# A change to a kernel

A Trainium2 kernel in raw Bass. Each change is traced through the code before it is run; then its result is given, and at the end why.

## The inputs

The reference program's inputs, by name, type and shape:

~~~text
x: float32 [128, 64, 384]
adj: float32 [128, 64, 64]
L0_gnn_Wl: float32 [2, 384, 384]
L0_gnn_bl: float32 [2, 384]
L0_gnn_Ws: float32 [2, 384, 384]
L0_gnn_bs: float32 [2, 384]
L0_gnn_Wr: float32 [2, 384, 384]
L0_gnn_br: float32 [2, 384]
L0_gnn_ln_w: float32 [2, 384]
L0_gnn_ln_b: float32 [2, 384]
L1_gnn_W_left: float32 [384, 384]
L1_gnn_b_left: float32 [384]
L1_gnn_W_self: float32 [384, 384]
L1_gnn_b_self: float32 [384]
L1_gnn_W_right: float32 [384, 384]
L1_gnn_b_right: float32 [384]
L1_gnn_gamma: float32 [384]
L1_gnn_beta: float32 [384]
~~~

## The kernel

This version passes the check below. Parts that the changes do not touch are left out, as marked.

~~~python
import concourse.bass as bass
from concourse import mybir
from contextlib import ExitStack
F32 = mybir.dt.float32
F32R = mybir.dt.float32r
ALU = mybir.AluOpType
ACT = mybir.ActivationFunctionType
AX = mybir.AxisListType
P = 128
NODES = 64
D = 384
CH = D // P
DX = D + 2
TILES = 64
PAIRS = TILES // 2
PHASES = 3
STEPS = PHASES * PAIRS
SCALE = float(D) ** -0.5
LN_EPS = 1e-5
GNN_EPS = 1e-12
GUARD = 1e-10
WARM_UP = 3
HI, LO = 0, 1
LEFT, RIGHT, SELF = 0, 1, 2
ROW_GAMMA, ROW_BETA, ROW_LEFT, ROW_RIGHT, ROW_SELF = range(5)
PIECES = 3 * CH
Q = 32
QUARTERS = P // Q
RUN = 2 * CH * Q
PASSES = ((HI, HI), (HI, LO), (LO, HI))
HALVES = (slice(0, NODES), slice(NODES, P))
class Step:
    def __init__(self, phase, half, parity):
        self.half, self.parity = half, parity
        self.n = 2 * half + parity
        self.phase = self.n // PAIRS if isinstance(half, int) else phase
        self.g = self.n - PAIRS * self.phase
        self.bounded = self.phase != 1
        self.normal = self.n - (PAIRS if self.phase == 2 else 0)
    def before_bounded(self):
        return self.normal if self.bounded else PAIRS
    def ahead(self, k):
        parity = self.parity + k
        return Step(self.phase, self.half + parity // 2, parity % 2)
    def exists(self):
        return not isinstance(self.n, int) or 0 <= self.n < STEPS
    def tile(self, k):
        return 2 * self.n + k
    def slot(self, k):
        return bass.ds(2 * self.g + k, 1)
def at_least(eng, sem, value):
    if not isinstance(value, int) or value > 0:
        eng.wait_ge(sem, value)
PIECES_IN = {1: 2, PAIRS - 4: 1, PAIRS - 3: 2, PAIRS - 2: 2, PAIRS - 1: 2}
def pieces_of(s):
    if not isinstance(s.n, int) or s.phase + 1 == PHASES or s.g not in PIECES_IN:
        return []
    first = sum(count for g, count in PIECES_IN.items() if g < s.g)
    return [(s.phase + 1, first + i) for i in range(PIECES_IN[s.g])]
def walk(eng, body):
    for phase in range(PHASES):
        first, last = phase * PAIRS // 2, (phase + 1) * PAIRS // 2 - 1
        body(Step(phase, first, 0))
        body(Step(phase, first, 1))
        with eng.Fori(first + 1, last - 1) as half:
            body(Step(phase, half, 0))
            body(Step(phase, half, 1))
        for half in (last - 1, last):
            body(Step(phase, half, 0))
            body(Step(phase, half, 1))
def adj_gnn_program(nc, x, adj, weights, vectors, identity, triangles, out):
    x_pairs = x.rearrange("(g k p) d -> g p k d", k=2, p=P)
    out_pairs = out.rearrange("(g k p) d -> g p k d", k=2, p=P)
    squares = nc.dram_tensor("squares", (2, P, QUARTERS, RUN), F32, kind="Internal").ap()
    ctx = ExitStack()
    with ctx:
        def sb(name, shape, dt=F32):
            return ctx.enter_context(nc.sbuf_tensor(name, shape, dt))
        def bank(name):
            return ctx.enter_context(nc.psum_tensor(name, [P, 512], F32))
        def sem(name):
            return ctx.enter_context(nc.semaphore(name))
# ... lines 83 to 86 left out
        ident_r = sb("ident_r", [P, P], F32R)
        tri = sb("tri", [P, 5, NODES])
        nodes = sb("nodes", [P, 2 * D])
        turned = sb("turned", [P, QUARTERS, RUN])
        node_t = sb("node_t", [P, 2, 2, CH, 2, P], F32R)
        side_parts = sb("side_parts", [P, 2, 2, DX], F32R)
        score = sb("score", [P, 2, NODES])
        edge = sb("edge", [P, 2, NODES])
        cross = sb("cross", [P, 2, P], F32R)
        own_edge = sb("own_edge", [P, 2, NODES])
        edge_block = sb("edge_block", [P, 2, 2, P])
        attn_t = sb("attn_t", [P, 2, 2, 2, P], F32R)
        adj_in = sb("adj_in", [P, 2, NODES])
        context = sb("context", [P, 2, D])
        row_max = sb("row_max", [P, 2], F32R)
        max_bias = sb("max_bias", [P, 2])
        max_diag = sb("max_diag", [P, 2, NODES], F32R)
        same_graph = sb("same_graph", [P, P], F32R)
        total = sb("total", [P, 2, 2])
# ... lines 106 to 119 left out
        ident = ident_r[:, :].bitcast(F32)
        first_raw = rows[:, TILES - PIECES:TILES]
        side_bank = [[bank("left_bank0"), bank("left_bank1")], [bank("right_bank0"), bank("right_bank1")]]
        context_bank = [bank("context_bank0"), bank("context_bank1")]
        score_bank = bank("score_bank")
        edge_bank = bank("edge_bank")
        first_bank = [edge_bank, score_bank]
        max_rows = edge_bank[:, 0:2 * NODES].rearrange("p (k i) -> p k i", k=2)
        score_copy = cross[:, :, 0:NODES]
        scores4 = score_bank[:, :].rearrange("p (k a j) -> p k a j", k=2, a=2)
        source = nodes[:, :].rearrange("p (k d) -> p k d", k=2)
        source_blocks = nodes[:, :].rearrange("p (n q y) -> p q n y", q=QUARTERS, y=Q)
        moved = nodes[:, :].rearrange("p (a e) -> p a e", a=QUARTERS)
        moved_rows = nodes[:, :].rearrange("p (a n r) -> p n a r", a=QUARTERS, r=Q)
        identity_in = sem("identity_in")
        triangles_in = sem("triangles_in")
        piece_in = [sem("piece_in0"), sem("piece_in1")]
        bias_rows_in = [sem("bias_rows_in0"), sem("bias_rows_in1")]
        norm_rows_in = [sem("norm_rows_in0"), sem("norm_rows_in1")]
# ... lines 139 to 157 left out
        squares_out = sem("squares_out")
        nodes_in = sem("nodes_in")
        first_moved = sem("first_moved")
        first_rounded = sem("first_rounded")
        node_hi = sem("node_hi")
        node_lo = sem("node_lo")
        scored = sem("scored")
        cross_copied = sem("cross_copied")
        cross_turned = sem("cross_turned")
        score_summed = sem("score_summed")
        max_done = sem("max_done")
        max_placed = sem("max_placed")
        max_bias_done = sem("max_bias_done")
        max_spread = sem("max_spread")
        total_done = sem("total_done")
        shift_done = sem("shift_done")
        exp_done = sem("exp_done")
        edge_done = sem("edge_done")
        own_done = sem("own_done")
# ... lines 177 to 198 left out
        def vector_row(phase, v, extra=0):
            return vector_rows[:, phase % 2, v * D:(v + 1) * D + extra]
        def node_rows(s, part):
            return node_t[:, s.parity, :, :, part].rearrange("p k c (a r) -> p (k c) a r", r=Q)
        def piece_part(phase, i, part):
            return weight[:, phase % 2, i // CH, i % CH, part]
        block = ctx.enter_context(nc.Block())
        @block.sync
        def _(sp):
            def load_x(s):
                at_least(sp, in_stats_done, 2 * s.n - 2)
                sp.dma_start(rows[:, bass.ds(2 * s.g, 2), :],
                             x_pairs[bass.ds(s.g, 1)].rearrange("g p k d -> p (g k) d")).then_inc(x_in[s.parity], 16)
            def load_residual(s):
                at_least(sp, post_done, s.tile(0) - 2)
                sp.dma_start(rows[:, bass.ds(2 * s.g, 2), :],
                             x_pairs[bass.ds(s.g, 1)].rearrange("g p k d -> p (g k) d")).then_inc(residual_in[s.parity], 16)
            def load_adj(s):
                at_least(sp, edge_done, s.n)
                sp.dma_start(adj_in[:, :, :], adj[:, bass.ds(2 * s.g, 2), :]).then_inc(adj_arrived, 16)
            def load_piece(phase, i):
                n = (phase - 1) * PIECES + i
                at_least(sp, piece_lo, n - 1)
                sp.dma_start(piece[:, n % 2], weights[phase, i]).then_inc(piece_in[n % 2], 16)
            def load_bias_rows(phase):
                if phase > 1:
                    for side in (LEFT, RIGHT):
                        sp.wait_ge(side_seeded[side], 2 * PAIRS * (phase - 1))
                    sp.wait_ge(self_seeded, 2 * PAIRS * (phase - 1))
                sp.dma_start(vector_rows[:, phase % 2, ROW_LEFT * D:(ROW_SELF + 1) * D].rearrange("p (v d) -> p v d", d=D),
                             vectors[phase, ROW_LEFT:ROW_SELF + 1].partition_broadcast(P)).then_inc(bias_rows_in[phase % 2], 16)
            def load_norm_rows(phase):
                if phase > 1:
                    sp.wait_ge(post_done, 2 * PAIRS * (phase - 1))
                sp.dma_start(vector_rows[:, phase % 2, ROW_GAMMA * D:(ROW_BETA + 1) * D].rearrange("p (v d) -> p v d", d=D),
                             vectors[phase, ROW_GAMMA:ROW_BETA + 1].partition_broadcast(P)).then_inc(norm_rows_in[phase % 2], 16)
            def store(s):
                at_least(sp, post_done, s.tile(2))
                sp.dma_start(out_pairs[bass.ds(s.g, 1)].rearrange("g p k d -> p (g k) d"), rows[:, bass.ds(2 * s.g, 2), :])\
                  .then_inc(out_written[s.parity], 16)
            def write_squares(s):
                sp.dma_start(squares[s.parity], turned[:, :, :]).then_inc(squares_out, 16)
            def read_squares(s):
                for q in range(QUARTERS):
                    sp.dma_start(moved[q * Q:(q + 1) * Q], squares[s.parity].rearrange("(a y) q e -> q y a e", y=Q)[q])\
                      .then_inc(nodes_in, 16)
            def body(s):
                prev, nxt, after, third, fourth = s.ahead(-1), s.ahead(1), s.ahead(2), s.ahead(3), s.ahead(4)
                if fourth.exists() and fourth.phase == 0:
                    load_x(fourth)
                if nxt.exists():
                    load_adj(nxt)
                for phase, i in pieces_of(s):
                    load_piece(phase, i)
                if s.phase == 1:
                    load_residual(s)
                if isinstance(s.n, int) and s.g == PAIRS - 3 and s.phase + 1 < PHASES:
                    load_bias_rows(s.phase + 1)
                    load_norm_rows(s.phase + 1)
                if third.exists():
                    sp.wait_ge(nodes_turned, third.n - 1)
                elif after.exists():
                    sp.wait_ge(node_lo, after.n)
                    sp.wait_ge(squares_out, 16 * (after.n - 1))
                if after.exists():
                    read_squares(after)
                if third.exists():
                    write_squares(third)
                if prev.exists() and prev.phase == 2:
                    store(prev)
            def load_first(w):
                sp.dma_start(first_raw[:, w * CH:(w + 1) * CH], weights[0, w * CH:(w + 1) * CH].rearrange("c p e -> p c e"))\
                  .then_inc(first_in[w], 16)
            def load_first_bias(w):
                sp.dma_start(vector_row(0, ROW_LEFT + w), vectors[0, ROW_LEFT + w].partition_broadcast(P)).then_inc(first_bias_in[w], 16)
# ... lines 274 to 290 left out
            for k in range(2):
                sp.wait_ge(post_done, final.tile(k) + 1)
                sp.dma_start(out_pairs[final.g, :, k], rows[:, 2 * final.g + k]).then_inc(out_written[final.parity], 16)
            sp.wait_ge(out_written[0], 16 * PAIRS // 2)
            sp.wait_ge(out_written[1], 16 * (PAIRS // 2 + 1))
        @block.tensor
        def _(pe):
            def transpose_first(s):
                at_least(pe, score_summed, 2 * s.n)
                for k in range(2):
                    pe.wait_ge(source_ready, s.tile(k) + 1)
                    for c in range(CH):
                        mm = nc.tensor.transpose(first_bank[k][:, c * P:(c + 1) * P], source[:, k, c * P:(c + 1) * P], ident)
                    mm.then_inc(first_moved, 1)
            def scores(s):
                pe.wait_ge(node_hi, s.n + 1)
                pe.wait_ge(node_lo, s.n + 1)
                at_least(pe, score_summed, 2 * s.n)
                for k in range(2):
                    for c in range(CH):
                        t = node_t[:, s.parity, k, c].rearrange("p a r -> p (a r)")
                        mm = nc.tensor.matmul(score_bank[:, k * 256:(k + 1) * 256], t[:, 0:P], t,
                                              start=(k == 0 and c == 0), stop=(c == CH - 1), skip_group_check=True)
                mm.then_inc(scored, 1)
            def turn_cross(s):
                pe.wait_ge(cross_copied, s.n + 1)
                for k in range(2):
                    mm = nc.tensor.matmul(score_bank[:, k * 256:k * 256 + P], cross[:, k], ident_r[:, :],
                                          start=False, stop=True, skip_group_check=True)
                mm.then_inc(cross_turned, 1)
            def spread_max(s):
                pe.wait_ge(max_placed, s.n + 1 - PAIRS)
                nc.tensor.matmul(edge_bank[:, 0:2 * NODES], same_graph[:, :], max_diag[:, :, :].rearrange("p k i -> p (k i)"),
                                 start=True, stop=True).then_inc(max_spread, 1)
            def project(s, k, w, bank, done, within=None):
                for c in range(CH):
                    if c == CH - 1 and within is not None:
                        within()
                    for a, b in PASSES:
                        mm = nc.tensor.matmul(bank[:, 0:D], node_t[:, s.parity, k, c, a], weight[:, s.phase % 2, w, c, b],
                                              start=False, stop=(c, a) == (CH - 1, LO), skip_group_check=True)
                        if (c, a) == (CH - 1, LO):
                            mm.then_inc(done, 1)
            def weights_split(s, k, w):
                if isinstance(s.n, int) and s.g == 0 and k == 0:
                    if s.phase == 0:
                        pe.wait_ge(first_lo[w], CH)
                    else:
                        pe.wait_ge(piece_lo, (s.phase - 1) * PIECES + (w + 1) * CH)
            def project_side(s, k, side, within=None):
                pe.wait_ge(node_hi, s.n + 1)
                pe.wait_ge(node_lo, s.n + 1)
                pe.wait_ge(side_seeded[side], s.tile(k) + 1)
                weights_split(s, k, side)
                project(s, k, side, side_bank[side][k], side_product[side], within=within)
            def project_self(s, k):
                pe.wait_ge(self_seeded, s.tile(k) + 1)
                weights_split(s, k, SELF)
                project(s, k, SELF, context_bank[k], self_product)
            def weigh(s, k):
                pe.wait_ge(attn_hi, s.n + 1)
                pe.wait_ge(attn_lo, s.n + 1)
                pe.wait_ge(self_scaled, s.tile(k) + 1)
                for side in (RIGHT, LEFT):
                    pe.wait_ge(side_hi[side], s.tile(k) + 1)
                    pe.wait_ge(side_lo[side], s.tile(k) + 1)
                    for a, b in PASSES:
                        mm = nc.tensor.matmul(context_bank[k][:, 0:DX], attn_t[:, a, k, 1 - side], side_parts[:, side, b],
                                              start=False, stop=(side == LEFT and a == LO), skip_group_check=True)
                mm.then_inc(context_product, 1)
            def body(s):
                prev, nxt = s.ahead(-1), s.ahead(1)
                project_side(s, 0, RIGHT)
                if prev.exists():
                    weigh(prev, 1)
                project_side(s, 0, LEFT)
                if isinstance(s.n, int) and s.n == 0:
                    transpose_first(nxt)
                project_self(s, 0)
                if nxt.exists():
                    scores(nxt)
                project_side(s, 1, RIGHT)
                if nxt.exists():
                    turn_cross(nxt)
                weigh(s, 0)
                project_side(s, 1, LEFT, within=(lambda: spread_max(nxt)) if nxt.exists() and not nxt.bounded else None)
                project_self(s, 1)
            def open_bank(bank):
                return nc.tensor.matmul(bank[:, :], edge_block[:, 0, 0],
                                        edge_block[:, :, :, :].rearrange("p k u r -> p (k u r)"), start=True, stop=True)
            pe.wait_ge(consts_set, 1)
            for k in range(2):
                open_bank(side_bank[RIGHT][k])
                open_bank(side_bank[LEFT][k])
                mm = open_bank(context_bank[k])
            mm.then_inc(banks_open, 1)
            pe.wait_ge(ident_rounded, 1)
            start = Step(0, 0, 0)
            transpose_first(start)
            scores(start)
            open_bank(edge_bank)
            turn_cross(start)
            walk(pe, body)
            weigh(Step(2, STEPS // 2 - 1, 1), 1)
        @block.scalar
        def _(act):
            def fill_source(s, k):
                if isinstance(s.n, int) and s.n in (1, 2):
                    act.wait_ge(first_moved, 2 * s.n)
                elif isinstance(s.n, int) and s.n == 3:
                    act.wait_ge(nodes_turned, 1)
                elif not isinstance(s.n, int) or s.n > 3:
                    act.wait_ge(node_lo, s.n - 1)
                if s.phase == 1:
                    nc.scalar.activation(source[:, k:k + 1], rows[:, s.slot(k)], ACT.Relu).then_inc(source_ready, 1)
                else:
                    act.wait_ge(in_shift_done, s.normal + 1)
                    nc.scalar.activation(source[:, k:k + 1], rows[:, s.slot(k)], ACT.Relu, bias=in_shift[:, k:k + 1],
                                         scale=in_rstd[:, k:k + 1]).then_inc(source_ready, 1)
            def split_nodes(s):
                act.wait_ge(nodes_in, 16 * QUARTERS * (s.n - 1))
                nc.scalar.activation(node_rows(s, HI), moved_rows, ACT.Copy).then_inc(node_hi, 1)
            def split_first_nodes(s):
                for k in range(2):
                    act.wait_ge(first_moved, s.tile(k) + 1)
                    nc.scalar.activation(node_t[:, s.parity, k, :, HI], first_bank[k][:, 0:D].rearrange("p (c r) -> p c r", c=CH), ACT.Copy)\
                      .then_inc(first_rounded if k == 0 else node_hi, 1)
            def copy_cross(s):
                act.wait_ge(scored, s.n + 1)
                at_least(act, score_summed, 2 * s.n)
                nc.scalar.activation(cross[:, :, :], scores4[:, :, 1, :], ACT.Copy).then_inc(cross_copied, 1)
            def totals(s):
                act.wait_ge(max_bias_done, s.n + 1 - PAIRS)
                act.wait_ge(den_done, s.tile(0) - 2)
                for k in range(2):
                    nc.scalar.activation(score_copy[:, k], score[:, k], ACT.Exp, bias=max_bias[:, k:k + 1], scale=SCALE,
                                         accum_out=total[:, s.parity, k:k + 1]).then_inc(total_done, 1)
            def exponentials(s):
                if not s.bounded:
                    act.wait_ge(shift_done, s.n + 1 - PAIRS)
                    nc.scalar.activation(score[:, :, :], score[:, :, :], ACT.Exp, scale=SCALE).then_inc(exp_done, 2)
                    return
                act.wait_ge(score_summed, 2 * s.n + 2)
                at_least(act, den_done, s.tile(0) - 2)
                for k in range(2):
                    nc.scalar.activation(score[:, k], score[:, k], ACT.Exp, scale=SCALE,
                                         accum_out=total[:, s.parity, k:k + 1]).then_inc(exp_done, 1)
            def split_edges(s):
                act.wait_ge(blocks_placed, s.n + 1)
                at_least(act, context_product, s.tile(0))
                nc.scalar.activation(attn_t[:, HI].rearrange("p k u r -> p (k u r)"), edge_block[:, :, :, :].rearrange("p k u r -> p (k u r)"),
                                     ACT.Copy).then_inc(attn_hi, 1)
            def bias_row_here(s, k, w):
                if isinstance(s.n, int) and s.g == 0 and k == 0:
                    act.wait_ge(first_bias_in[w] if s.phase == 0 else bias_rows_in[s.phase % 2], 16)
            def seed_side(s, k, side):
                bias_row_here(s, k, side)
                at_least(act, side_lo[side], s.tile(k) - 1)
                nc.scalar.activation(side_bank[side][k][:, 0:D], vector_row(s.phase, ROW_LEFT + side), ACT.Copy)\
                  .then_inc(side_seeded[side], 1)
            def split_side(s, k, side):
                act.wait_ge(side_product[side], s.tile(k) + 1)
                at_least(act, context_product, s.tile(k))
                nc.scalar.activation(side_parts[:, side, HI, 0:D], side_bank[side][k][:, 0:D], ACT.Copy).then_inc(side_hi[side], 1)
            def seed_self(s, k):
                bias_row_here(s, k, SELF)
                at_least(act, centred, s.tile(k) - 1)
                nc.scalar.activation(context_bank[k][:, 0:DX], vector_row(s.phase, ROW_SELF, 2), ACT.Copy)\
                  .then_inc(self_seeded, 1)
            def scale_self(s, k):
                act.wait_ge(self_product, s.tile(k) + 1)
                act.wait_ge(diag_done, s.n + 1)
                nc.scalar.activation(context_bank[k][:, 0:DX], context_bank[k][:, 0:DX], ACT.Identity,
                                     scale=diag[:, s.parity, k:k + 1]).then_inc(self_scaled, 1)
            def split_piece(phase, i):
                n = (phase - 1) * PIECES + i
                act.wait_ge(piece_in[n % 2], 16 * (n // 2 + 1))
                nc.scalar.activation(piece_part(phase, i, HI), piece[:, n % 2], ACT.Copy).then_inc(piece_hi, 1)
            def split_first(w):
                act.wait_ge(first_in[w], 16)
                for i in range(w * CH, (w + 1) * CH):
                    nc.scalar.activation(piece_part(0, i, HI), first_raw[:, i], ACT.Copy).then_inc(first_hi[w], 1)
            def first_step(s):
                nxt, second, third = s.ahead(1), s.ahead(2), s.ahead(3)
                split_side(s, 0, RIGHT)
                seed_self(s, 0)
                split_first_nodes(nxt)
                split_side(s, 0, LEFT)
                split_edges(s)
                seed_side(s, 1, RIGHT)
                scale_self(s, 0)
                copy_cross(nxt)
                seed_side(s, 1, LEFT)
                fill_source(second, 0)
                fill_source(second, 1)
                split_side(s, 1, RIGHT)
                seed_self(s, 1)
                exponentials(nxt)
                seed_side(nxt, 0, RIGHT)
                fill_source(third, 0)
                fill_source(third, 1)
                split_side(s, 1, LEFT)
                seed_side(nxt, 0, LEFT)
                scale_self(s, 1)
            def body(s):
                if isinstance(s.n, int) and s.n == 0:
                    return first_step(s)
                nxt, third = s.ahead(1), s.ahead(3)
                pieces = pieces_of(s)
                if nxt.exists():
                    split_nodes(nxt)
                split_side(s, 0, RIGHT)
                seed_self(s, 0)
                if third.exists():
                    fill_source(third, 0)
                    fill_source(third, 1)
                if s.bounded:
                    split_edges(s)
                split_side(s, 0, LEFT)
                if not s.bounded:
                    split_edges(s)
                seed_side(s, 1, RIGHT)
                scale_self(s, 0)
                if nxt.exists():
                    copy_cross(nxt)
                seed_side(s, 1, LEFT)
                if len(pieces) > 0:
                    split_piece(*pieces[0])
                split_side(s, 1, RIGHT)
                seed_self(s, 1)
                if nxt.exists() and nxt.bounded:
                    exponentials(nxt)
                if nxt.exists() and not nxt.bounded:
                    totals(nxt)
                if nxt.exists():
                    seed_side(nxt, 0, RIGHT)
                split_side(s, 1, LEFT)
                if nxt.exists() and not nxt.bounded:
                    exponentials(nxt)
                if len(pieces) > 1:
                    split_piece(*pieces[1])
                if nxt.exists():
                    seed_side(nxt, 0, LEFT)
                scale_self(s, 1)
            act.wait_ge(identity_in, 16)
            nc.scalar.activation(ident_r[:, :], context[:, 0, 0:P], ACT.Copy).then_inc(ident_rounded, 1)
            start = Step(0, 0, 0)
            fill_source(start, 0)
# ... lines 539 to 545 left out
            split_first(LEFT)
            fill_source(start.ahead(1), 0)
            fill_source(start.ahead(1), 1)
            exponentials(start)
            split_first(SELF)
            walk(act, body)
        @block.vector
        def _(dve):
            def input_stats(s, k):
                if s.phase == 0:
                    dve.wait_ge(x_in[s.parity], 16 * (s.half + 1))
                at_least(dve, in_rstd_done, s.normal)
                nc.vector.bn_stats(in_stats[:, k], rows[:, s.slot(k)]).then_inc(in_stats_raw, 1)
            def gather_input(s, k):
                dve.wait_ge(in_stats_raw, 2 * s.normal + k + 1)
                nc.vector.memset(gate[:, k:k + 1], 0.0)
                nc.vector.bn_aggr(in_moments[:, k], in_stats[:, k]).then_inc(in_stats_done, 1)
            def input_shift(s):
                dve.wait_ge(in_rstd_done, s.normal + 1)
                at_least(dve, source_ready, s.tile(0))
                nc.vector.scalar_tensor_tensor(in_shift[:, :], in_moments[:, :, 0], -1.0, in_rstd[:, :],
                                               ALU.mult, ALU.mult).then_inc(in_shift_done, 1)
            def turn_nodes(s):
                dve.wait_ge(source_ready, s.tile(2))
                at_least(dve, squares_out, 16 * (s.n - 2))
                nc.vector.transpose(turned[:, :, :], source_blocks).then_inc(nodes_turned, 1)
            def split_nodes(s):
                dve.wait_ge(node_hi, s.n + 1)
                nc.vector.tensor_tensor(node_rows(s, LO), moved_rows, node_rows(s, HI).bitcast(F32), ALU.subtract).then_inc(node_lo, 1)
            def split_first_nodes(s):
                for k in range(2):
                    if k == 0:
                        dve.wait_ge(first_rounded, s.n + 1)
                    else:
                        dve.wait_ge(node_hi, s.n + 1)
                    mm = nc.vector.tensor_tensor(node_t[:, s.parity, k, :, LO],
                                                 first_bank[k][:, 0:D].rearrange("p (c r) -> p c r", c=CH),
                                                 node_t[:, s.parity, k, :, HI].bitcast(F32), ALU.subtract)
                mm.then_inc(node_lo, 1)
            def sum_scores(s):
                dve.wait_ge(cross_turned, s.n + 1)
                for h, half in enumerate(HALVES):
                    nc.vector.tensor_tensor(score[half], scores4[half, :, 0, h * NODES:(h + 1) * NODES],
                                            cross[half, :, h * NODES:(h + 1) * NODES].bitcast(F32),
                                            ALU.add).then_inc(score_summed, 1)
            def row_maximum(s):
                dve.wait_ge(score_summed, 2 * s.n + 2)
                nc.vector.tensor_reduce(row_max[:, :], score[:, :, :], op=ALU.max, axis=AX.X).then_inc(max_done, 1)
            def place_max(s):
                dve.wait_ge(max_done, s.n + 1 - PAIRS)
                nc.vector.tensor_tensor(max_diag[:, :, :], tri[:, 4:5, :].to_broadcast([P, 2, NODES]),
                                        row_max[:, :].bitcast(F32).unsqueeze(2).to_broadcast([P, 2, NODES]), ALU.mult).then_inc(max_placed, 1)
                nc.vector.scalar_tensor_tensor(max_bias[:, :], row_max[:, :].bitcast(F32), 2 * SCALE, minus_half[:, :],
                                               ALU.mult, ALU.mult).then_inc(max_bias_done, 1)
            def shift_scores(s):
                dve.wait_ge(max_spread, s.n + 1 - PAIRS)
                dve.wait_ge(total_done, 2 * (s.n + 1 - PAIRS))
                nc.vector.tensor_tensor(score[:, :, :], score[:, :, :], max_rows, ALU.subtract).then_inc(shift_done, 1)
            def mask_edges(s):
                dve.wait_ge(exp_done, 2 * s.n + 2)
                dve.wait_ge(adj_arrived, 16 * (s.n + 1))
                at_least(dve, blocks_placed, s.n)
                at_least(dve, own_done, s.n)
                nc.vector.tensor_tensor(edge[:, :, :], score[:, :, :], adj_in[:, :, :], ALU.mult).then_inc(edge_done, 1)
            def denominator(s, k):
                dve.wait_ge(context_product, s.tile(k) + 1)
                dve.wait_ge(exp_done, 2 * s.n + 2)
                at_least(dve, den_sq_done, s.n)
                nc.vector.scalar_tensor_tensor(den[:, k:k + 1], total[:, s.parity, k:k + 1], GUARD, context_bank[k][:, D:D + 1],
                                               ALU.mult, ALU.add).then_inc(den_done, 1)
            def diagonal(s):
                dve.wait_ge(own_done, s.n + 1)
                nc.vector.tensor_reduce(diag[:, s.parity], own_edge[:, :, :], op=ALU.add, axis=AX.X).then_inc(diag_done, 1)
            def squared_denominator(s):
                dve.wait_ge(den_done, s.tile(2))
                at_least(dve, spread_done, s.n)
                nc.vector.tensor_tensor(den_sq[:, :], den[:, :], den[:, :], ALU.mult).then_inc(den_sq_done, 1)
            def split_first(w):
                for i in range(CH):
                    dve.wait_ge(first_hi[w], i + 1)
                    nc.vector.tensor_tensor(piece_part(0, w * CH + i, LO), first_raw[:, w * CH + i],
                                            piece_part(0, w * CH + i, HI).bitcast(F32), ALU.subtract).then_inc(first_lo[w], 1)
            def split_edges(s):
                dve.wait_ge(attn_hi, s.n + 1)
                nc.vector.tensor_tensor(attn_t[:, LO].rearrange("p k u r -> p (k u r)"),
                                        edge_block[:, :, :, :].rearrange("p k u r -> p (k u r)"),
                                        attn_t[:, HI].rearrange("p k u r -> p (k u r)").bitcast(F32),
                                        ALU.subtract).then_inc(attn_lo, 1)
            def split_side(s, k, side):
                dve.wait_ge(side_hi[side], s.tile(k) + 1)
                nc.vector.tensor_tensor(side_parts[:, side, LO, 0:D], side_bank[side][k][:, 0:D],
                                        side_parts[:, side, HI, 0:D].bitcast(F32), ALU.subtract).then_inc(side_lo[side], 1)
            def context_stats(s, k):
                dve.wait_ge(context_product, s.tile(k) + 1)
                nc.vector.bn_stats(stats[:, k], context_bank[k][:, 0:D]).then_inc(stats_done, 1)
            def gather_moments(s, k):
                dve.wait_ge(stats_done, s.tile(k) + 1)
                nc.vector.memset(gate[:, 2 + k:3 + k], 0.0)
                nc.vector.bn_aggr(moments[:, k], stats[:, k]).then_inc(moments_done, 1)
            def spreads(s):
                dve.wait_ge(moments_done, s.tile(2))
                dve.wait_ge(den_sq_done, s.n + 1)
                nc.vector.scalar_tensor_tensor(spread[:, :], den_sq[:, :], GNN_EPS, moments[:, :, 1],
                                               ALU.mult, ALU.add).then_inc(spread_done, 1)
            def centre(s, k):
                if isinstance(s.n, int) and s.g == 0:
                    dve.wait_ge(norm_rows_in[s.phase % 2], 16 * (s.phase // 2 + 1))
                dve.wait_ge(moments_done, s.tile(k) + 1)
                at_least(dve, post_done, s.tile(k) - 1)
                nc.vector.scalar_tensor_tensor(context[:, k], context_bank[k][:, 0:D], moments[:, k, 0:1],
                                               vector_row(s.phase, ROW_GAMMA),
                                               ALU.subtract, ALU.mult).then_inc(centred, 1)
            def norm(s, k):
                dve.wait_ge(rstd_done, s.n + 1)
                dve.wait_ge(centred, s.tile(k) + 1)
                to, done = (rows[:, s.slot(k)], post_done) if s.phase == 0 else (context[:, k:k + 1], normed)
                nc.vector.scalar_tensor_tensor(to, context[:, k:k + 1], rstd[:, k:k + 1],
                                               vector_row(s.phase, ROW_BETA).unsqueeze(1),
                                               ALU.mult, ALU.add).then_inc(done, 1)
            def residual(s, k):
                dve.wait_ge(normed, s.tile(k) + 1 - 2 * PAIRS)
                if s.phase == 1:
                    dve.wait_ge(residual_in[s.parity], 16 * (s.half + 1 - PAIRS // 2))
                nc.vector.scalar_tensor_tensor(rows[:, s.slot(k)], context[:, k:k + 1], 0.0, rows[:, s.slot(k)], ALU.max, ALU.add).then_inc(post_done, 1)
            def gather_stats(s):
                for k in range(2):
                    input_stats(s, k)
                    gather_input(s, k)
            def first_step(s):
                nxt, second, third, fourth = s.ahead(1), s.ahead(2), s.ahead(3), s.ahead(4)
                diagonal(s)
                split_first_nodes(nxt)
                split_side(s, 0, RIGHT)
                gather_stats(second)
                split_side(s, 0, LEFT)
                split_edges(s)
                input_shift(second)
                sum_scores(nxt)
                turn_nodes(second)
                split_side(s, 1, RIGHT)
                gather_stats(third)
                context_stats(s, 0)
                denominator(s, 0)
                mask_edges(nxt)
                input_shift(third)
                gather_moments(s, 0)
                turn_nodes(third)
                centre(s, 0)
                split_side(s, 1, LEFT)
                gather_stats(fourth)
                input_shift(fourth)
            def body(s):
                if isinstance(s.n, int) and s.n == 0:
                    return first_step(s)
                prev, nxt, third, fourth = s.ahead(-1), s.ahead(1), s.ahead(3), s.ahead(4)
                diagonal(s)
                if nxt.exists():
                    split_nodes(nxt)
                if prev.exists():
                    context_stats(prev, 1)
                    denominator(prev, 1)
                split_side(s, 0, RIGHT)
                if prev.exists():
                    gather_moments(prev, 1)
                    squared_denominator(prev)
                    spreads(prev)
                if third.exists():
                    turn_nodes(third)
                split_side(s, 0, LEFT)
                split_edges(s)
                if prev.exists():
                    centre(prev, 1)
                if fourth.exists() and fourth.bounded:
                    input_stats(fourth, 0)
                    input_stats(fourth, 1)
                if prev.exists():
                    norm(prev, 0)
                if nxt.exists():
                    sum_scores(nxt)
                if nxt.exists() and not nxt.bounded:
                    row_maximum(nxt)
                    place_max(nxt)
                if fourth.exists() and fourth.bounded:
                    gather_input(fourth, 0)
                    gather_input(fourth, 1)
                if prev.exists() and prev.phase > 0:
                    residual(prev, 0)
                split_side(s, 1, RIGHT)
                if prev.exists():
                    norm(prev, 1)
                context_stats(s, 0)
                denominator(s, 0)
                if nxt.exists() and nxt.bounded:
                    mask_edges(nxt)
                gather_moments(s, 0)
                if fourth.exists() and fourth.bounded:
                    input_shift(fourth)
                if nxt.exists() and not nxt.bounded:
                    shift_scores(nxt)
                if prev.exists() and prev.phase > 0:
                    residual(prev, 1)
                centre(s, 0)
                if nxt.exists() and not nxt.bounded:
                    mask_edges(nxt)
                split_side(s, 1, LEFT)
            start = Step(0, 0, 0)
            nc.vector.memset(edge_block[:, :, :, :], 0.0)
            for h, half in enumerate(HALVES):
                nc.vector.memset(same_graph[half, half].bitcast(F32), 1.0)
                nc.vector.memset(same_graph[half, HALVES[1 - h]].bitcast(F32), 0.0)
            nc.vector.memset(side_parts[:, :, HI, D:D + 1].bitcast(F32), 1.0)
            nc.vector.memset(side_parts[:, :, LO, D:D + 1].bitcast(F32), 0.0)
# ... lines 758 to 760 left out
            nc.vector.memset(minus_half[:, :], -0.5)
            nc.vector.memset(ln_eps[:, :], LN_EPS).then_inc(consts_set, 1)
            gather_stats(start)
            input_shift(start)
            gather_stats(start.ahead(1))
            split_first_nodes(start)
            input_shift(start.ahead(1))
            split_first(RIGHT)
            split_first(LEFT)
            sum_scores(start)
            mask_edges(start)
            split_first(SELF)
            walk(dve, body)
            final = Step(2, STEPS // 2 - 1, 1)
            context_stats(final, 1)
            denominator(final, 1)
            gather_moments(final, 1)
            squared_denominator(final)
            spreads(final)
            centre(final, 1)
            for k in range(2):
                norm(final, k)
                residual(final, k)
        @block.gpsimd
        def _(pool):
            def input_rstd(s):
                pool.wait_ge(in_stats_done, 2 * s.normal + 2)
                at_least(pool, source_ready, s.tile(0))
                nc.gpsimd.tensor_tensor(in_spread[:, :], in_moments[:, :, 1], ln_eps[:, :], ALU.add).then_inc(in_spread_done, 1)
                pool.wait_ge(in_spread_done, s.normal + 1)
                nc.gpsimd.tensor_tensor(in_rstd[:, :], in_spread[:, :], minus_half[:, :], ALU.pow).then_inc(in_rstd_done, 1)
            def output_rstd(s):
                pool.wait_ge(spread_done, s.n + 1)
                nc.gpsimd.tensor_tensor(rstd[:, :], spread[:, :], minus_half[:, :], ALU.pow).then_inc(rstd_done, 1)
            def place_edges(s):
                pool.wait_ge(edge_done, s.n + 1)
                at_least(pool, diag_done, s.n)
                nc.gpsimd.tensor_tensor(own_edge[:, :, :], edge[:, :, :], tri[:, 4:5, :].to_broadcast([P, 2, NODES]), ALU.mult)\
                  .then_inc(own_done, 1)
                at_least(pool, attn_lo, s.n)
                nc.gpsimd.tensor_tensor(edge_block[:, :, :, :].rearrange("p k u (h j) -> p k (u h) j", h=2),
                                        edge[:, :, :].unsqueeze(2).to_broadcast([P, 2, 4, NODES]),
                                        tri[:, 0:4, :].unsqueeze(1).to_broadcast([P, 2, 4, NODES]), ALU.mult).then_inc(blocks_placed, 1)
            def split_piece(phase, i):
                n = (phase - 1) * PIECES + i
                pool.wait_ge(piece_hi, n + 1)
                nc.gpsimd.tensor_tensor(piece_part(phase, i, LO), piece[:, n % 2], piece_part(phase, i, HI).bitcast(F32),
                                        ALU.subtract).then_inc(piece_lo, 1)
            def first_step(s):
                input_rstd(s.ahead(2))
                input_rstd(s.ahead(3))
                place_edges(s.ahead(1))
                input_rstd(s.ahead(4))
            def body(s):
                if isinstance(s.n, int) and s.n == 0:
                    return first_step(s)
                prev, nxt, fourth = s.ahead(-1), s.ahead(1), s.ahead(4)
                pieces = pieces_of(s)
                if prev.exists():
                    output_rstd(prev)
                if fourth.exists() and fourth.bounded:
                    input_rstd(fourth)
                if len(pieces) > 0:
                    split_piece(*pieces[0])
                if len(pieces) > 1:
                    split_piece(*pieces[1])
                if nxt.exists():
                    place_edges(nxt)
            pool.wait_ge(consts_set, 1)
            start = Step(0, 0, 0)
            input_rstd(start)
            input_rstd(start.ahead(1))
            pool.wait_ge(triangles_in, 16)
            place_edges(start)
            walk(pool, body)
            output_rstd(Step(2, STEPS // 2 - 1, 1))
def kernel(**inputs):
    import numpy as np
    import concourse.bacc as bacc
    from concourse.bass_utils import run_bass_kernel_spmd
    given = {name: np.asarray(value) for name, value in inputs.items()}
    def layer(kind, name):
        return [given["L0_gnn_" + kind[0]][0], given["L0_gnn_" + kind[0]][1], given["L1_gnn_" + kind[1]]][name]
    matrices = [[layer(kind, n) for kind in (("Wl", "W_left"), ("Wr", "W_right"), ("Ws", "W_self"))] for n in range(PHASES)]
    rows = [[layer(kind, n) for kind in (("ln_w", "gamma"), ("ln_b", "beta"), ("bl", "b_left"), ("br", "b_right"), ("bs", "b_self"))]
            for n in range(PHASES)]
    below = np.tril(np.ones((NODES, NODES), np.float32), -1)
    empty = np.zeros_like(below)
    own = np.eye(NODES, dtype=np.float32)
    triangles = [np.stack(t, axis=1) for t in ([below.T, empty, below, empty, own], [empty, below.T, empty, below, own])]
    arrays = {
        "x": np.ascontiguousarray(given["x"].reshape(TILES * P, D)),
        "adj": np.ascontiguousarray(given["adj"].transpose(0, 2, 1).reshape(TILES, P, NODES).transpose(1, 0, 2)),
        "weights": np.ascontiguousarray(np.stack([np.stack([m.T.reshape(CH, P, D) for m in ms]) for ms in matrices])
                                        .reshape(PHASES, 3 * CH, P, D)),
# ... lines 856 to 860 left out
    aps = [nc.dram_tensor(name, a.shape, mybir.dt.from_np(a.dtype), kind="ExternalInput").ap() for name, a in arrays.items()]
    out = nc.dram_tensor("out", (TILES * P, D), F32, kind="ExternalOutput").ap()
    adj_gnn_program(nc, *aps, out)
    result = run_bass_kernel_spmd(nc, [arrays], core_ids=[0])
    return result.results[0]["out"].reshape(TILES * P // NODES, NODES, D)
~~~

## The check

Each version is built for the chip and then run in the instruction-level simulator with its race detector on. The run must end, and the outputs must be finite and agree with the reference within bounds. A version can fail by a data race, a semaphore race, a deadlock, NaN or inf, wrong values, a read of memory that it has not written, or a refusal by the build. The simulator fills memory that was never written with NaN and refuses most reads of bytes that still belong to an earlier tile.

## Change 1, to the kernel above

~~~diff
--- before.py
+++ after.py
@@ -36,6 +36,7 @@
         self.phase = self.n // PAIRS if isinstance(half, int) else phase
         self.g = self.n - PAIRS * self.phase
         self.bounded = self.phase != 1
+        self.squared = self.phase == 0
         self.normal = self.n - (PAIRS if self.phase == 2 else 0)
     def before_bounded(self):
         return self.normal if self.bounded else PAIRS
@@ -126,6 +127,8 @@
         first_bank = [edge_bank, score_bank]
         max_rows = edge_bank[:, 0:2 * NODES].rearrange("p (k i) -> p k i", k=2)
         score_copy = cross[:, :, 0:NODES]
+        cross_upper = cross[:, 0, :].rearrange("p (k j) -> p k j", k=2)
+        cross_lower = own_edge[:, :, :]
         scores4 = score_bank[:, :].rearrange("p (k a j) -> p k a j", k=2, a=2)
         source = nodes[:, :].rearrange("p (k d) -> p k d", k=2)
         source_blocks = nodes[:, :].rearrange("p (n q y) -> p q n y", q=QUARTERS, y=Q)
@@ -164,6 +167,9 @@
         scored = sem("scored")
         cross_copied = sem("cross_copied")
         cross_turned = sem("cross_turned")
+        squares_turned = sem("squares_turned")
+        lower_turned = sem("lower_turned")
+        cross_added = sem("cross_added")
         score_summed = sem("score_summed")
         max_done = sem("max_done")
         max_placed = sem("max_placed")
@@ -313,7 +319,7 @@
                                               start=(k == 0 and c == 0), stop=(c == CH - 1), skip_group_check=True)
                 mm.then_inc(scored, 1)
             def turn_cross(s):
-                pe.wait_ge(cross_copied, s.n + 1)
+                pe.wait_ge(cross_copied, 2 * s.n + 2)
                 for k in range(2):
                     mm = nc.tensor.matmul(score_bank[:, k * 256:k * 256 + P], cross[:, k], ident_r[:, :],
                                           start=False, stop=True, skip_group_check=True)
@@ -370,7 +376,7 @@
                 if nxt.exists():
                     scores(nxt)
                 project_side(s, 1, RIGHT)
-                if nxt.exists():
+                if nxt.exists() and not nxt.squared:
                     turn_cross(nxt)
                 weigh(s, 0)
                 project_side(s, 1, LEFT, within=(lambda: spread_max(nxt)) if nxt.exists() and not nxt.bounded else None)
@@ -388,8 +394,6 @@
             start = Step(0, 0, 0)
             transpose_first(start)
             scores(start)
-            open_bank(edge_bank)
-            turn_cross(start)
             walk(pe, body)
             weigh(Step(2, STEPS // 2 - 1, 1), 1)
         @block.scalar
@@ -418,7 +422,11 @@
             def copy_cross(s):
                 act.wait_ge(scored, s.n + 1)
                 at_least(act, score_summed, 2 * s.n)
-                nc.scalar.activation(cross[:, :, :], scores4[:, :, 1, :], ACT.Copy).then_inc(cross_copied, 1)
+                if not s.squared:
+                    nc.scalar.activation(cross[:, :, :], scores4[:, :, 1, :], ACT.Copy).then_inc(cross_copied, 2)
+                    return
+                for h, half in enumerate(HALVES):
+                    nc.scalar.activation(cross_upper[half], scores4[half, :, 1, h * NODES:(h + 1) * NODES], ACT.Copy).then_inc(cross_copied, 1)
             def totals(s):
                 act.wait_ge(max_bias_done, s.n + 1 - PAIRS)
                 act.wait_ge(den_done, s.tile(0) - 2)
@@ -582,12 +590,26 @@
                                                  first_bank[k][:, 0:D].rearrange("p (c r) -> p c r", c=CH),
                                                  node_t[:, s.parity, k, :, HI].bitcast(F32), ALU.subtract)
                 mm.then_inc(node_lo, 1)
+            def turn_cross(s):
+                dve.wait_ge(cross_copied, 2 * s.n + 2)
+                for h, half in enumerate(HALVES):
+                    mm = nc.vector.transpose(cross_lower[half], scores4[half, :, 1, h * NODES:(h + 1) * NODES])
+                mm.then_inc(squares_turned, 1)
+                dve.wait_ge(squares_turned, s.n + 1)
+                for q in range(QUARTERS):
+                    to, side, at = q ^ 1, q % 2, q // 2 * NODES
+                    mm = nc.vector.transpose(cross_lower[to * Q:(to + 1) * Q, :, side * Q:(side + 1) * Q],
+                                             scores4[q * Q:(q + 1) * Q, :, 1, at + (1 - side) * Q:at + (2 - side) * Q])
+                mm.then_inc(lower_turned, 1)
             def sum_scores(s):
-                dve.wait_ge(cross_turned, s.n + 1)
+                if s.squared:
+                    dve.wait_ge(cross_added, s.n + 1)
+                else:
+                    dve.wait_ge(cross_turned, s.n + 1 - PAIRS)
                 for h, half in enumerate(HALVES):
+                    other = cross_lower[half] if s.squared else cross[half, :, h * NODES:(h + 1) * NODES].bitcast(F32)
                     nc.vector.tensor_tensor(score[half], scores4[half, :, 0, h * NODES:(h + 1) * NODES],
-                                            cross[half, :, h * NODES:(h + 1) * NODES].bitcast(F32),
-                                            ALU.add).then_inc(score_summed, 1)
+                                            other, ALU.add).then_inc(score_summed, 1)
             def row_maximum(s):
                 dve.wait_ge(score_summed, 2 * s.n + 2)
                 nc.vector.tensor_reduce(row_max[:, :], score[:, :, :], op=ALU.max, axis=AX.X).then_inc(max_done, 1)
@@ -680,8 +702,9 @@
                 split_side(s, 0, LEFT)
                 split_edges(s)
                 input_shift(second)
+                turn_cross(nxt)
+                turn_nodes(second)
                 sum_scores(nxt)
-                turn_nodes(second)
                 split_side(s, 1, RIGHT)
                 gather_stats(third)
                 context_stats(s, 0)
@@ -720,7 +743,9 @@
                     input_stats(fourth, 1)
                 if prev.exists():
                     norm(prev, 0)
-                if nxt.exists():
+                if nxt.exists() and nxt.squared:
+                    turn_cross(nxt)
+                if nxt.exists() and not nxt.squared:
                     sum_scores(nxt)
                 if nxt.exists() and not nxt.bounded:
                     row_maximum(nxt)
@@ -731,6 +756,8 @@
                 if prev.exists() and prev.phase > 0:
                     residual(prev, 0)
                 split_side(s, 1, RIGHT)
+                if nxt.exists() and nxt.squared:
+                    sum_scores(nxt)
                 if prev.exists():
                     norm(prev, 1)
                 context_stats(s, 0)
@@ -767,6 +794,7 @@
             input_shift(start.ahead(1))
             split_first(RIGHT)
             split_first(LEFT)
+            turn_cross(start)
             sum_scores(start)
             mask_edges(start)
             split_first(SELF)
@@ -789,6 +817,9 @@
                 nc.gpsimd.tensor_tensor(in_spread[:, :], in_moments[:, :, 1], ln_eps[:, :], ALU.add).then_inc(in_spread_done, 1)
                 pool.wait_ge(in_spread_done, s.normal + 1)
                 nc.gpsimd.tensor_tensor(in_rstd[:, :], in_spread[:, :], minus_half[:, :], ALU.pow).then_inc(in_rstd_done, 1)
+            def add_cross(s):
+                pool.wait_ge(lower_turned, s.n + 1)
+                nc.gpsimd.tensor_tensor(cross_lower, cross_lower, cross_upper.bitcast(F32), ALU.add).then_inc(cross_added, 1)
             def output_rstd(s):
                 pool.wait_ge(spread_done, s.n + 1)
                 nc.gpsimd.tensor_tensor(rstd[:, :], spread[:, :], minus_half[:, :], ALU.pow).then_inc(rstd_done, 1)
@@ -808,6 +839,7 @@
                                         ALU.subtract).then_inc(piece_lo, 1)
             def first_step(s):
                 input_rstd(s.ahead(2))
+                add_cross(s.ahead(1))
                 input_rstd(s.ahead(3))
                 place_edges(s.ahead(1))
                 input_rstd(s.ahead(4))
@@ -820,6 +852,8 @@
                     output_rstd(prev)
                 if fourth.exists() and fourth.bounded:
                     input_rstd(fourth)
+                if nxt.exists() and nxt.squared:
+                    add_cross(nxt)
                 if len(pieces) > 0:
                     split_piece(*pieces[0])
                 if len(pieces) > 1:
@@ -831,6 +865,7 @@
             input_rstd(start)
             input_rstd(start.ahead(1))
             pool.wait_ge(triangles_in, 16)
+            add_cross(start)
             place_edges(start)
             walk(pool, body)
             output_rstd(Step(2, STEPS // 2 - 1, 1))
~~~

### Trace

1. Hunks in order.
 - `Step` gains `squared` (phase 0).
 - Two views: `cross_upper` (`cross[:, 0, :]` as [P,2,64], F32R) and `cross_lower` (all of `own_edge`).
 - Three semaphores: `squares_turned`, `lower_turned`, `cross_added`.
 - Tensor `turn_cross` waits `2 * s.n + 2` and is skipped for squared steps. The start loses `open_bank(edge_bank)` and `turn_cross(start)`.
 - Scalar `copy_cross` makes two half copies into `cross_upper`, or one full copy adding 2.
 - Vector gains `turn_cross` (six block transposes from `score_bank` to `own_edge`). `sum_scores` waits on `cross_added`, or on `cross_turned` less PAIRS.
 - Vector first step and body are reordered, and the start gains `turn_cross(start)`.
 - Pool gains `add_cross` in the start, first step and body.

2. Is the arithmetic the same? `scores` leaves HI·HI in `scores4[..0..]` and C = HI·LO in `scores4[..1..]`. The old sum was HI·HI + Cᵀ + C on each 64×64 diagonal block. The Trainium skill, on the Vector engine, says its transpose works in separate 32×32 blocks, so each block is turned where it stands. The first pair of transposes therefore puts the diagonal blocks right and the off-diagonal ones in each other's place. The second pass must then overwrite the off-diagonal ones.
 - q=0: `to`=1, `side`=0, `at`=0. Input is partitions 0–31, columns 32–63; output is partitions 32–63, columns 0–31.
 - q=1: `to`=0, `side`=1. Input is partitions 32–63, columns 0–31; output is partitions 0–31, columns 32–63.
 - q=2: `to`=3, `at`=64. Input columns 96–127; output is partitions 96–127, columns 0–31.
 - q=3: `to`=2. Input columns 64–95; output is partitions 64–95, columns 32–63.
 
 Block (a,b)ᵀ lands at (b,a) each time. `cross_lower` becomes Cᵀ, and `add_cross` makes it Cᵀ + C. `sum_scores` adds the HI·HI block at `h * NODES`, so the values agree.

3. Are the new operands legal? The transposes read fp32 from PSUM and write fp32 to SBUF; each has one input. Free sizes are 2×64 and 2×32, whole 32-blocks, and start partitions are multiples of 32. Input and output start in different quadrants in the second pass. The skill's hang rule concerns two SBUF tensor inputs, which a transpose lacks. It does not state a rule against an output in another quadrant, which leaves a small risk with the builder. `add_cross` touches `own_edge` and `cross` only, both SBUF, so Pool keeps out of PSUM. The `sum_scores` inputs are one PSUM and one SBUF.

4. Do the counts fit? `cross_copied` gains 2 on every step: two half copies in phase 0, one increment of 2 later. At n=0 the vector waits 2; at n=31, 64; the tensor queue at n=32 waits 66 = 64 + 2. `cross_turned` first rises at n=32, and `s.n + 1 - PAIRS` is 1 there. At n=95 it is 64, matching 64 turns. `cross_added` and `lower_turned` rise once per squared step: start, first step (n=1), then bodies s=1..30 for n=2..31. Inside the loop the phase argument stays 0 and the furthest `ahead(4)` is still in the phase; the unrolled halves compute phase from integers, so body(31) sees n=32 as not squared. The counts are consistent on all queues.

5. Does the second transpose pass race with the first? Only the h=1 transpose increments `squares_turned`, and the vector waits for it. The Vector queue is strict FIFO, and an instruction whose output starts in another quadrant is held until earlier ones finish; h=0 starts at quadrant 0, h=1 at 2, so h=1 completing implies h=0 completed. The four second transposes each change output quadrant (1,0,3,2), so the last one's `lower_turned` covers all four.

6. Who still uses `own_edge` when `turn_cross(nxt)` writes it? Pool wrote it in `place_edges(s)`; `diagonal(s)` waited `own_done` and read it. Is that read finished? Scalar `scale_self(s, 0)` waits `diag_done` at `s.n + 1`, and it stands before `copy_cross(nxt)` in both `first_step` and `body`; the vector waits on that copy. So the read is ordered, not merely issued earlier. Afterwards `place_edges(nxt)` waits `edge_done`, which follows `exp_done`, which follows `score_summed`, hence the read in `sum_scores`. Closed both ways.

7. `cross_upper` reuse: `copy_cross(s)` waits `score_summed` 2n; that sum waited `cross_added` n, so Pool's read of the previous contents is over. At n=32 the full copy waits 64, which covers n=31. Pool's read of the new contents follows `lower_turned`, which follows both half copies.

8. `score_bank` conflicts: scalar copies follow `scored`; vector transposes follow both copies; `sum_scores` follows Pool; the next `scores` waits `score_summed` 2n. In step 0, `transpose_first(nxt)` waits 2 before touching the bank. No two engines meet there.

9. What did the removed tensor lines order? `open_bank(edge_bank)` read `edge_block` after `scores(start)`. The remaining opens read `edge_block` before `scores(start)`. Pool's first write to `edge_block` now follows `scored` through copy, turn, add, sum, exp and edge; matmuls complete in program order, so those reads are done. `edge_bank` is later written by transposes, which overwrite, and by `spread_max` with `start=True`, so it needs no opening. Columns 0–127 are written before `max_rows` is read. In `node_t`, reuse is still guarded by `scale_self(prev, 1)` waiting `self_product`.

10. Deadlock in the first step? Vector `turn_cross(1)` needs `copy_cross(1)`, which needs `scale_self(0,0)`, whose `diag_done` and `self_product` come earlier. `turn_nodes(2)` now precedes `sum_scores(1)` and waits `source_ready` 6. Scalar's `fill_source(second)` needs `first_moved` 4 and `in_shift_done` 3, both before; it stands ahead of `exponentials(nxt)`, so it does not need the sum. Pool reaches `add_cross(1)` after `input_rstd(2)`, needing `in_stats_done` 6 from the earlier `gather_stats(second)`. No cycle.

11. Deadlock in a body, say s=10? Pool's `input_rstd(14)` stands before `add_cross(11)` and needs `in_stats_done` 30. The vector's `gather_input(fourth, ·)` lies between `turn_cross(11)` and `sum_scores(11)`, so it is issued before the vector waits on Pool. `output_rstd(9)` needs `spreads(9)`, earlier still. The vector's `split_side(10,1,RIGHT)` needs scalar's matching copy, which needs `context_product` 21 from `weigh(10,0)`; that needs `attn_lo` and `side_lo`, already issued. Scalar's `exponentials(11)` comes after that copy. At s=28..31 `fourth` is in phase 1 and not bounded, so that Pool wait vanishes. No cycle.

12. Start: Pool's `add_cross(start)` follows `input_rstd(1)`, which needs `in_stats_done` 4 and `source_ready` 2, both earlier. The scalar lines around `copy_cross(start)` are left out; nothing printed contradicts them.

13. Weighing: no fault was found. The riskiest new access is the vector's overwrite of `own_edge`, closed by `act.wait_ge(diag_done, s.n + 1)` ahead of `copy_cross`. The remaining doubt is a builder rule for transposes from PSUM across quadrants, and the unseen start lines. The forecast is that the version passes.

Verdict before the run: it passes the check (chance of passing: 82 in 100).

### Result

The version passed the check. It also gave the right result on a Trainium2 chip.

## Why change 1 passed

A near version deadlocked:

~~~text
DeadlockException: Deadlock detected!
simulate(): machine quiescent with 31 timeline(s) still parked — deadlock:
  core 0 I-3332: parked on SemWait { wait: SyncWait { sync_type: semaphore, id: 150, ant_name: Some("score_summed"), wait_mode: sem_ge_imm, wait_value: Some(4), wait_reg: None }, receive_overhead_ns: 8 }
  core 0 I-4869: parked on SemWait { wait: SyncWait { sync_type: semaphore, id: 149, ant_name: Some("cross_added"), wait_mode: sem_ge_imm, wait_value: Some(2), wait_reg: None }, receive_overhead_ns: 7 }
[cut]
~~~

From that version to this one:

~~~diff
--- before.py
+++ after.py
@@ -840,6 +840,6 @@
             def first_step(s):
                 input_rstd(s.ahead(2))
+                add_cross(s.ahead(1))
                 input_rstd(s.ahead(3))
-                add_cross(s.ahead(1))
                 place_edges(s.ahead(1))
                 input_rstd(s.ahead(4))
~~~

The likeliest place to break was the first step's order on Pool. On the Vector queue the first step issues `gather_stats(second)`, `input_shift(second)`, `turn_cross(nxt)`, `turn_nodes(second)`, `sum_scores(nxt)`, and only later `gather_stats(third)`. `sum_scores` for step 1 waits for `cross_added` to reach 2.

Here Pool runs `input_rstd(s.ahead(2))` and then `add_cross(s.ahead(1))`. The first needs `in_stats_done` 6, issued earlier on Vector; the second needs `lower_turned` 2, from `turn_cross(nxt)`. So `cross_added` reaches 2 with nothing further from Vector.

In the near version `add_cross(s.ahead(1))` stood after `input_rstd(s.ahead(3))`. That call waits for `in_stats_done` 8, which only `gather_stats(third)` supplies, behind the Vector wait. Pool and Vector then wait on each other. The message matches: one timeline is parked on `cross_added` at 2, which is Vector's `sum_scores`. Another is parked on `score_summed` at 4, likely `exponentials(nxt)` on the scalar queue, `2 * s.n + 2` with n = 1; the message does not name the engine.

The rule comes from the code: each queue meets its waits in the order written. The version passed in the simulator and on the chip. The near version on a chip: not run.

The trace in hindsight. The forecast was right. Step 10 decided it: Pool reaches `add_cross(1)` after `input_rstd(2)`, whose `in_stats_done` 6 comes from a `gather_stats(second)` issued before Vector waits. It did not say that `input_rstd(3)`, needing 8, must stay behind `add_cross(1)`. Step 11 closes the same pattern in the body, with `in_stats_done` 30 for s=10.

Step 12 rests partly on left-out lines, for the scalar queue's start. Step 13 ranked the `own_edge` overwrite as riskiest; the near version broke on Pool's order instead. The pass settles step 3's doubt about the cross-quadrant transposes from PSUM for this build, and the unseen start lines.

To carry over. When a step of a chain moves to another engine's queue, list the waits standing before it on that queue, and check that none needs work issued behind the wait that this step must release; check an unrolled first step separately from the loop body.
